# Tail of the last pair's FFN: hidden layer and GELU split into two half-width jobs across TensorE, ScalarE and VectorE

A Trainium2 kernel in raw Bass, reviewed for correctness before it was run.

## The reference

~~~python
import numpy as np
import jax
import jax.numpy as jnp
def _softmax(x, axis=-1):
    return jax.nn.softmax(x, axis=axis)
def _gelu(x):
    return jax.nn.gelu(x, approximate=True)
def _silu(x):
    return jax.nn.silu(x)
def _sigmoid(x):
    return jax.nn.sigmoid(x)
def _layernorm(x, axis=-1, eps=1e-05):
    m = jnp.mean(x, axis=axis, keepdims=True)
    v = jnp.var(x, axis=axis, keepdims=True)
    return (x - m) / jnp.sqrt(v + eps)
def _scatter_add(tgt, idx, src, axis=0):
    return tgt.at[idx].add(src)
def _segment_sum(src, seg, n):
    return jax.ops.segment_sum(src, seg, n)
kernel_name = 'mk_xattn_ffn_d1_seqx_r8_81d914'
def setup_inputs(seed: int=0):
    np.random.seed(seed)
    _w = jnp.asarray
    def _rec_inputs():
        import jax
        import jax.numpy as jnp
        _rk = jax.random.key(seed)
        x = -0.0002928 + 1 * jax.random.normal(jax.random.fold_in(_rk, 1), (8, 56, 128), jnp.float32)
        _lenS = 56 - jax.random.randint(jax.random.fold_in(_rk, 7), (8,), 0, max(1, 56 // 4) + 1, jnp.int32)
        _lenS2 = 1500 - jax.random.randint(jax.random.fold_in(_rk, 8), (8,), 0, max(1, 1500 // 4) + 1, jnp.int32)
        _ctx_1024P = jax.random.normal(jax.random.fold_in(_rk, 11), (8, 16, 128), jnp.float32)
        _ctx_1024c = jax.random.dirichlet(jax.random.fold_in(_rk, 511), 0.3 * jnp.ones((16,), jnp.float32), (8, 1500))
        _ctx_1024t = jnp.einsum('bsk,bkd->bsd', _ctx_1024c, _ctx_1024P)
        _ctx_1024t = _ctx_1024t * jax.lax.rsqrt(jnp.mean(jnp.square(_ctx_1024t)) + 1e-12) * 0.953939
        ctx_1024 = -1.39393e-06 + 0.999914 * (_ctx_1024t + 0.3 * jax.random.normal(jax.random.fold_in(_rk, 611), (8, 1500, 128), jnp.float32))
        _validS = jnp.arange(56)[None, :] < _lenS[:, None]
        _validS2 = jnp.arange(1500)[None, :] < _lenS2[:, None]
        _causal = jnp.tril(jnp.ones((56, 56), dtype=bool))
        mask_BxS_ik0 = jnp.where(jnp.broadcast_to(_validS[:, :], (8, 56)), 0, 1).astype(jnp.int32)
        return (x, ctx_1024, mask_BxS_ik0)
    x, ctx_1024, mask_BxS_ik0 = _rec_inputs()
    def _L0_xattn_setup():
        import jax, jax.numpy as jnp
        import numpy as np
        HEADS = 16
        DIM_HEAD = 64
        SCALE = DIM_HEAD ** (-0.5)
        MASK_NEG = 1000000.0
        def _split_heads(t):
            b, n, _ = t.shape
            return t.reshape(b, n, HEADS, DIM_HEAD).transpose(0, 2, 1, 3)
        key = jax.random.key(seed)
        ks = jax.random.split(key, 6)
        B, N, M, D = (2, 256, 256, 128)
        inner = HEADS * DIM_HEAD
        x = jax.random.normal(ks[0], (B, N, D), dtype=jnp.float32)
        context = jax.random.normal(ks[1], (B, M, D), dtype=jnp.float32)
        mask = jax.random.randint(ks[2], (B, N), 0, 2, dtype=jnp.int32)
        Wq = jax.random.normal(ks[3], (D, inner), dtype=jnp.float32) * D ** (-0.5)
        Wkv = jax.random.normal(ks[4], (D, 2 * inner), dtype=jnp.float32) * D ** (-0.5)
        Wout = jax.random.normal(ks[5], (inner, D), dtype=jnp.float32) * inner ** (-0.5)
        bout = jnp.zeros((D,), dtype=jnp.float32)
        return {'x': x, 'context': context, 'mask': mask, 'Wq': Wq, 'Wkv': Wkv, 'Wout': Wout, 'bout': bout}
    _L0_xattn_all = _L0_xattn_setup()
    _L0_xattn_in = {k: v for k, v in _L0_xattn_all.items() if k in ('Wq', 'Wkv', 'Wout', 'bout')}
    del _L0_xattn_all
    def _L0_ffn_setup():
        import jax, jax.numpy as jnp
        import numpy as np
        NUM_EXPERTS = 8
        D_MODEL = 128
        D_FF = 512
        BATCH, SEQ = (2, 512)
        key = jax.random.key(seed)
        k_x, k_w1, k_w2 = jax.random.split(key, 3)
        x = jax.random.normal(k_x, (BATCH, SEQ, D_MODEL), dtype=jnp.float32)
        w1 = jax.random.normal(k_w1, (NUM_EXPERTS, D_MODEL, D_FF), dtype=jnp.float32) * (1.0 / np.sqrt(D_MODEL))
        b1 = jnp.zeros((NUM_EXPERTS, D_FF), dtype=jnp.float32)
        w2 = jax.random.normal(k_w2, (NUM_EXPERTS, D_FF, D_MODEL), dtype=jnp.float32) * (1.0 / np.sqrt(D_FF))
        b2 = jnp.zeros((NUM_EXPERTS, D_MODEL), dtype=jnp.float32)
        return {'x': x, 'w1': w1, 'b1': b1, 'w2': w2, 'b2': b2}
    _L0_ffn_all = _L0_ffn_setup()
    _L0_ffn_in = {k: v for k, v in _L0_ffn_all.items() if k in ('w1', 'b1', 'w2', 'b2')}
    del _L0_ffn_all
    return {'x': x, 'ctx_1024': ctx_1024, 'mask_BxS_ik0': mask_BxS_ik0, 'L0_xattn_Wq': _L0_xattn_in['Wq'], 'L0_xattn_Wkv': _L0_xattn_in['Wkv'], 'L0_xattn_Wout': _L0_xattn_in['Wout'], 'L0_xattn_bout': _L0_xattn_in['bout'], 'L0_ffn_w1': _L0_ffn_in['w1'], 'L0_ffn_b1': _L0_ffn_in['b1'], 'L0_ffn_w2': _L0_ffn_in['w2'], 'L0_ffn_b2': _L0_ffn_in['b2']}
def reference(x, ctx_1024, mask_BxS_ik0, L0_xattn_Wq, L0_xattn_Wkv, L0_xattn_Wout, L0_xattn_bout, L0_ffn_w1, L0_ffn_b1, L0_ffn_w2, L0_ffn_b2):
    import jax
    import jax.numpy as jnp
    def _L0_xattn_ref(x, context, mask, Wq, Wkv, Wout, bout):
        import jax, jax.numpy as jnp
        import numpy as np
        HEADS = 16
        DIM_HEAD = 64
        SCALE = DIM_HEAD ** (-0.5)
        MASK_NEG = 1000000.0
        def _split_heads(t):
            b, n, _ = t.shape
            return t.reshape(b, n, HEADS, DIM_HEAD).transpose(0, 2, 1, 3)
        kv = context @ Wkv
        k, v = jnp.split(kv, 2, axis=-1)
        q = x @ Wq
        q, k, v = (_split_heads(q), _split_heads(k), _split_heads(v))
        dots = jnp.einsum('bhnd,bhmd->bhnm', q, k) * SCALE
        dots = dots - (1.0 - mask.astype(jnp.float32))[:, None, :, None] * MASK_NEG
        attn = jax.nn.softmax(dots, axis=-1)
        out = jnp.einsum('bhnm,bhmd->bhnd', attn, v)
        b, h, n, d = out.shape
        out = out.transpose(0, 2, 1, 3).reshape(b, n, h * d)
        return out @ Wout + bout
    def _L0_ffn_ref(x, w1, b1, w2, b2):
        import jax, jax.numpy as jnp
        import numpy as np
        NUM_EXPERTS = 8
        D_MODEL = 128
        D_FF = 512
        BATCH, SEQ = (2, 512)
        B, S, D = x.shape
        E = w1.shape[0]
        T = B * S // E
        tokens = x.reshape(E, T, D)
        h = jnp.einsum('etd,edf->etf', tokens, w1) + b1[:, None, :]
        h = jax.nn.gelu(h)
        y = jnp.einsum('etf,efd->etd', h, w2) + b2[:, None, :]
        return y.reshape(B, S, D)
    x = x + _L0_xattn_ref(_layernorm(x, axis=-1), ctx_1024, mask_BxS_ik0, L0_xattn_Wq, L0_xattn_Wkv, L0_xattn_Wout, L0_xattn_bout)
    x = x + _L0_ffn_ref(_layernorm(x, axis=-1), L0_ffn_w1, L0_ffn_b1, L0_ffn_w2, L0_ffn_b2)
    return x
_drawn_inputs = setup_inputs
def setup_inputs(seed=0):
    import zlib
    import numpy as np
    out = dict(_drawn_inputs(seed))
    spreads = {'L0_xattn_bout': (0.0, 0.1), 'L0_ffn_b1': (0.0, 0.1), 'L0_ffn_b2': (0.0, 0.1)}
    factors = {}
    for name, (base, spread) in spreads.items():
        noise = np.random.default_rng([zlib.crc32(name.encode()), seed]).standard_normal(out[name].shape)
        drawn = base * np.exp(spread * noise) if base else spread * noise
        out[name] = jnp.asarray(drawn.astype(out[name].dtype))
    for name, factor in factors.items():
        out[name] = (out[name] * factor).astype(out[name].dtype)
    return out
~~~

## The kernel before

This version passed the check below.

Parts that the change does not touch are left out, as marked.

~~~python
from contextlib import ExitStack
import concourse.bass as bass
from concourse import mybir
F32 = mybir.dt.float32
F32R = mybir.dt.float32r
I32 = mybir.dt.int32
ALU = mybir.AluOpType
ACT = mybir.ActivationFunctionType
AX = mybir.AxisListType
HEADS = 16
DIM_HEAD = 64
SCALE = DIM_HEAD ** -0.5
MASK_NEG = 1000000.0
LN_EPS = 1e-5
GELU_CUBIC = 0.044715
GELU_SLOPE = 2.0 * (2.0 / 3.141592653589793) ** 0.5
P = 128
class Batch:
    def __init__(self, i, off):
        self.i, self.off, self.parity = i, off, off % 2
    def at(self, c, k):
        if self.i is None:
# ... lines 23 to 49 left out
def xattn_ffn(nc, x_pairs, ctx, ctx_t, mask_q, wq_t, wk_t, wv_t, w_out, b_out, w1, b1_t, w2, b2, out):
    B, N, D = out.shape
    M = ctx.shape[1]
    E, _, FF = w1.shape
    TM = 12
    MT = M // TM
    Q = HEADS * N
    QT = Q // P
    CH = Q // 2
    KM = 3
    MC = M // KM
    PAIRS = B // 2
    ROUNDS = PAIRS - 1
    FT = FF // P
    HP = HEADS // 2
    TOK = 64
    CHAINS, RING, LAST_DMA = 3, 4, 8
    SUM_PARTS = [9, 1, 10, 2, 11]
    SUMS = len(SUM_PARTS)
    SPLIT = [2, 4, 6, 7, 8, 9]
    PV_ORDER = [0, 1, 2, 3, 5, 4, 6, 7, 8, 9, 10, 11]
    SPLITS, CTX_HI_AT = len(SPLIT), (5, 11)
    CTX_PARTS = [slice(0, 3), slice(3, 6)]
    assert D == P and MT * TM == M and QT * P == Q and MC * KM == M and E == B and LAST_DMA % CHAINS == CHAINS - 1
    REFINE_AT, ATT_N_AT, Z_AT = (3, 3), (4, 3), (6, 2)
    QK_HI_AT = (0, 0)
    MAX_AT = [
# ... lines 77 to 81 left out
    SUM_AT, Y_AT, ZT_AT, HID_AT, OUT_AT = (3, 0), (5, 2), (7, 2), (8, 1), (11, 2)
    SUM_DRAINED, SUM_LO_AT = (3, 2), (1, 3)
    FOLD_AT = [(3, 0), (3, 2)]
    FIRST_SHIFT_AT, SHIFT_AT = (0, 1), (TM - 2, 3)
    ADD_AT = {(10, 2): (0,), (11, 0): (1, 2)}
    ADD_LATE = (3, 4)
    LAST_ADD_AT = {(10, 0): (0, 1), (11, 0): (2, 3)}
    GELU_AT = (9, 1)
    BEHIND = 2
    assert all(len(m) == QT * KM and FIRST_SHIFT_AT < m[0] and m[-1] < (TM - 2, 0) for m in MAX_AT)
    FIRST_JOBS = 2 + 2 * QT * KM + 2 + 4 + 2
    ROUND_JOBS = 2 * (QT * KM + 2 + 2) + 4
    with ExitStack() as stack:
        def sb(name, shape, dt=F32):
            return stack.enter_context(nc.sbuf_tensor(name, shape, dt))
        def sem(name):
            return stack.enter_context(nc.semaphore(name))
# ... lines 99 to 155 left out
        ps_s = stack.enter_context(nc.psum_tensor("ps_s", [P, 2, 2, 512], F32))
        ps_a = stack.enter_context(nc.psum_tensor("ps_a", [P, 2, 512], F32))
        ps_x = stack.enter_context(nc.psum_tensor("ps_x", [P, 2, 512], F32))
# ... lines 159 to 188 left out
        def ex(t):
            return ex_all[:, t if t < CHAINS else CHAINS + (t - CHAINS) % RING, :]
        def ctx_split(b, part):
            if part == 1:
                return ctx_sb[0:MT, b.parity, 7:10, :]
# ... lines 194 to 197 left out
            return SPLIT[:-1] if b.off == B - 1 else SPLIT
        def buffer_free(n):
            return read_by(SPLIT[n - 2]) if n >= 2 else read_by(SPLIT[SPLITS - 2 + n]) - TM
        def summed(t):
            return 1 + (SUM_PARTS.index(t) if t else 0)
        def added_by_dma(eng, b, t):
            adds = LAST_DMA // CHAINS
            eng.wait_ge(ex_added[t % CHAINS], b.at(16 * adds, 16 * (t // CHAINS)))
        def half(t):
            return t.rearrange("p (c q) -> p c q", c=2)
        def folded_heads(w, n):
            return w[:, :, :].rearrange("p (j r) d -> p r j d", r=2)[:, n % 2, 4 * (n // 2):4 * (n // 2) + 4, :]
        def tokens_of(first, end):
            return xn_t[:, first:end, :].rearrange("p i (e n) -> p (i e) n", e=2)[:, :, 0:N]
        def later_bank(h):
            return ps_a[:, h % 2, 0:(B - 2) * N].rearrange("p (b n) -> p b n", n=N)
        def new_jobs():
            return Tally(ROUND_JOBS, ROUNDS)
        @block.sync
        def _(sp):
            sp.dma_start(x_tok[:, :, :], x_pairs).then_inc(x_in, 16)
            for half_in, j in zip(wqk_in, (0, HP // 2)):
                for w, w_t in enumerate((wq_t, wk_t)):
                    sp.dma_start(wqk_raw[:, w, j:j + HP // 2], w_t[:, j:j + HP // 2]).then_inc(half_in, 16)
            def load_ctxt(b):
                n = b.at(1, 0)
                wait(sp, ctxt_lo_ready, b.at(KM, 0))
                sp.dma_start(ctxt_raw[:, :], ctx_t[bass.ds(n, 1), :, :].rearrange("a d m -> d (a m)")).then_inc(ctxt_in, 16)
            def load_ctx(b):
                n = b.at(1, 0)
                wait(sp, pv_done, b.at(TM, -TM))
                sp.dma_start(ctx_sb[0:MT, b.parity, :, :], ctx[bass.ds(n, 1), :, :].rearrange("a (t p) d -> p (a t) d", t=TM)).then_inc(ctx_in[b.parity], 16)
            def load_batch(b):
                load_ctxt(b)
                load_ctx(b)
            def load_experts(i):
                sp.dma_start(w1_sb[:, :, :], w1[bass.ds(i * 2, 2), :, :].rearrange("e d f -> d e f")).then_inc(ffn_in, 16)
                for e in range(2):
                    sp.dma_start(w2_sb[:, e, :, :], w2[bass.ds(i * 2 + e, 1), :, :].rearrange("a (t p) d -> p (a t) d", p=P)).then_inc(ffn_in, 16)
            def store_batch(i, e):
                sp.dma_start(out[bass.ds(i * 2 + e, 1), :, :].rearrange("a n d -> (a n) d"),
                             out_sb[TOK * e:TOK * e + N, :]).then_inc(out_stored, 16)
            def store_pair(i, drained):
                sp.wait_ge(job_free, drained)
                for e in range(2):
                    store_batch(i, e)
                sp.wait_ge(out_stored, i * 32 + 32)
            load_ctxt(Batch(None, 0))
            sp.dma_start(mask_sb[:, :], mask_q).then_inc(small_in, 16)
            sp.dma_start(b1_sb[:, :], b1_t).then_inc(small_in, 16)
            sp.dma_start(b2_sb[:, :, :], b2).then_inc(small_in, 16)
            sp.dma_start(bout_sb[:, :], b_out).then_inc(small_in, 16)
            sp.dma_start(wvo_raw[:, 0], wv_t).then_inc(wvo_in, 16)
            sp.dma_start(wvo_raw[:, 1], w_out).then_inc(wvo_in, 16)
            load_ctx(Batch(None, 0))
            sp.wait_ge(zeros_ready, 1)
            sp.wait_ge(fold_drained, 4)
            sp.dma_start(ex_all[MT:P, :, :], ex_sum[0:P - MT, 1, :].unsqueeze(1).to_broadcast([P - MT, CHAINS + RING, Q])).then_inc(rows_cleared, 16)
            load_batch(Batch(None, 1))
            load_experts(0)
            load_batch(Batch(None, 2))
            with sp.Fori(0, ROUNDS - 1) as i:
                load_batch(Batch(i, 3))
                load_batch(Batch(i, 4))
                store_pair(i, i * ROUND_JOBS + FIRST_JOBS + ROUND_JOBS)
                load_experts(i + 1)
            load_batch(Batch(None, B - 1))
            store_pair(ROUNDS - 1, FIRST_JOBS + ROUNDS * ROUND_JOBS)
            load_experts(ROUNDS)
            for e, drained in enumerate((2 + 3 + 2 + 2, 2 + 4 + 2 + 4)):
                sp.wait_ge(job_free, FIRST_JOBS + ROUNDS * ROUND_JOBS + drained)
                store_batch(ROUNDS, e)
            sp.wait_ge(out_stored, 32 * PAIRS)
        @block.tensor
        def _(pe):
            jobs = new_jobs()
            def job():
                wait(pe, job_free, jobs.value(jobs.n - 1))
                bank = jobs.n % 2
                jobs.add()
                return ps_x[:, bank, :]
            def fold_pair(banks, raw, m, filled):
                for j in range(4):
                    cols = slice(j * P, (j + 1) * P)
                    for r, bank in enumerate(banks):
                        rows = slice(64 * r, 64 * r + 64)
                        mm = nc.tensor.matmul(bank[:, cols], raw[rows, 0, 4 * m + j, :], raw[rows, 1, 4 * m + j, :],
                                              start=True, stop=True)
                        if j == 3:
                            mm.then_inc(filled, 1)
            def fold_qk(m):
                wait(pe, fold_drained, 2 * m)
# ... lines 290 to 296 left out
            def queries(bank, j):
                for k in range(4):
                    mm = nc.tensor.matmul(bank[:, k * 2 * N:(k + 1) * 2 * N].rearrange("p (b n) -> p b n", n=N),
                                          w_qk[:, 4 * j + k, :], tokens_of(0, 1), start=True, stop=True)
                mm.then_inc(qk_filled, 1)
            def later_queries(h):
                wait(pe, later_drained, h - 1)
                nc.tensor.matmul(later_bank(h), w_qk[:, h, :], tokens_of(1, PAIRS), start=True, stop=True).then_inc(later_filled, 1)
            def scores(b, t, between):
                u = b.parity
# ... lines 307 to 366 left out
            def max_job(b, k, t):
                bank = job()
                u = b.parity
                nc.tensor.matmul(bank[:, 0:MC], qk_hi[:, u, t * P:(t + 1) * P], ctxt_hi[:, u, k * MC:(k + 1) * MC],
                                 start=True, stop=True).then_inc(job_ready, 1)
            def sum_jobs(b):
                pe.wait_ge(sum_lo_ready, b.at(1, 1))
                for c in range(2):
                    bank = job()
                    cols = slice(c * CH, (c + 1) * CH)
                    nc.tensor.matmul(bank[:, 0:CH], ones_r[0:MT, :], sum_hi[0:MT, cols], start=True, stop=False)
                    nc.tensor.matmul(bank[:, 0:CH], ones_r[0:MT, :], sum_lo[0:MT, cols], start=False, stop=True).then_inc(job_ready, 1)
            def last_sum_job(b, c):
                bank = job()
                pe.wait_ge(ex_summed, b.at(SUMS, SUMS + c))
                nc.tensor.matmul(bank[:, 0:CH], ones[0:MT, :], ex_sum[0:MT, b.parity, c * CH:(c + 1) * CH],
                                 start=True, stop=True).then_inc(job_ready, 1)
            def y_job(pair):
                bank = job()
                for h in range(HEADS):
                    if h == 0:
                        pe.wait_ge(att_n_ready, 1 + (pair.at_pair(1, 2) if pair.half is None else B - 1 + pair.half))
                    if h == HP and pair.half == 1:
                        pe.wait_ge(att_n_ready, 1 + B + 1)
# ... lines 391 to 394 left out
                    else:
                        mm = nc.tensor.matmul(bank[pair.tokens(), 0:D], att_n[:, h, pair.tokens()], w_vo[:, h, :],
                                              start=(h == 0), stop=(h == HEADS - 1))
                mm.then_inc(job_ready, 1)
            zt_drained = [None]
            def zt_job(pair):
                bank = job()
                pe.wait_ge(z_ready, pair.at_pair(1))
                tokens = pair.tokens()
                nc.tensor.transpose(bank[:, tokens], z[tokens, :], ident[tokens, tokens]).then_inc(job_ready, 1)
                zt_drained[0] = jobs.value()
            def hidden_job(pair):
                bank = job()
                pe.wait_ge(job_free, zt_drained[0])
                pe.wait_ge(ffn_in, pair.at_pair(1, 48))
                for e in pair.experts():
                    for f in range(FT):
                        g = e * FT + f
                        mm = nc.tensor.matmul(bank[:, g * TOK:(g + 1) * TOK], w1_sb[:, e, f * P:(f + 1) * P],
                                              z_t[:, e * TOK:(e + 1) * TOK], start=True, stop=True)
                mm.then_inc(job_ready, 1)
            def out_job(pair):
                bank = job()
                pe.wait_ge(gelu_ready, pair.at_pair(1))
                for f in range(FT):
                    for e in pair.experts():
                        mm = nc.tensor.matmul(bank[e * TOK:(e + 1) * TOK, 0:D], hid[:, e * FT + f, :], w2_sb[:, e, f, :],
                                              start=(f == 0), stop=(f == FT - 1))
                mm.then_inc(job_ready, 1)
            def shift_jobs():
                for _ in range(2):
                    c = jobs.n % 2
                    shift_rows(job()[:, 0:CH], P, c, start=True).then_inc(job_ready, 1)
            def iteration(b, prepare=True, pair=None):
                def jobs_at(at):
                    if b.off == 0 and at == FIRST_SHIFT_AT:
                        shift_jobs()
                    if prepare and at == SHIFT_AT:
                        pe.wait_ge(shift_ready, b.later(1).at(1, 1))
                        shift_jobs()
                    if b.off == 0 and at in FOLD_AT:
                        fold_vo_jobs(FOLD_AT.index(at))
                    if b.off > 0 and at == SUM_AT:
                        sum_jobs(b.later(-1))
                    if prepare and at in MAX_AT[b.parity]:
                        k, t = divmod(MAX_AT[b.parity].index(at), QT)
                        if t == 0:
                            pe.wait_ge(ctxt_hi_in[k], b.at(16, 16))
# ... lines 443 to 451 left out
                for t in range(TM):
# ... lines 453 to 460 left out
                    jobs_at((t, 3))
            def xnt_job(first, end, step):
                bank = job()
                pe.wait_ge(xn_ready, step)
                for i in range(first, end):
                    mm = nc.tensor.transpose(bank[:, (i - first) * P:(i - first + 1) * P], xn_tok[:, i, :], ident[:, :])
                mm.then_inc(job_ready, 1)
            def keep_clock(n):
                for _ in range(n):
# ... lines 470 to 475 left out
            xnt_job(0, 1, 1)
            pe.wait_ge(job_free, jobs.value())
            maxima = 0
            def next_max():
# ... lines 480 to 496 left out
            for j in (2, 3):
                first_queries(j)
                next_max()
            pe.wait_ge(job_free, xnt_jobs)
            for h in range(HEADS):
                next_max()
                if h < HEADS - BEHIND:
                    later_queries(h)
            assert maxima == QT * KM
            iteration(Batch(None, 0))
            with pe.Fori(0, ROUNDS) as i:
                jobs.enter(i)
                iteration(Batch(i, 1))
                iteration(Batch(i, 2), pair=Pair(i))
            jobs.leave()
            last = Batch(None, B - 1)
            iteration(last, prepare=False, pair=Pair(None, ROUNDS, half=0))
            for c in range(2):
                last_sum_job(last, c)
            for c in range(2):
                last_probs_ctx(last, c)
            pair = Pair(None, ROUNDS, half=1)
            y_job(pair)
            out_job(Pair(None, ROUNDS, half=0))
            keep_clock(4)
            zt_job(pair)
            hidden_job(pair)
            keep_clock(8)
            out_job(pair)
        @block.scalar
        def _(act):
            jobs = new_jobs()
            steps = Tally(2 * 2 + 1 + 1, ROUNDS)
            def exponentials(b, t):
                src = ps_s[0:MT, t % 2, :, 0:CH]
                act.wait_ge(scores_ready, b.at(TM, t + 1))
                if b.i is None and b.off == 0 and t == 0:
                    act.wait_ge(rows_cleared, 16)
                if t < CHAINS:
                    wait(act, ex_summed, b.at(SUMS, summed(t) - SUMS))
                elif t < CHAINS + RING:
                    before = max(s for s in range(CHAINS, TM) if (s - t) % RING == 0)
                    wait(act, pv_done, b.at(TM, read_by(before) - TM))
                    if before > LAST_DMA:
                        wait(act, ex_summed, b.at(SUMS, summed(before) - SUMS))
                else:
                    act.wait_ge(pv_done, b.at(TM, read_by(t - RING)))
                    added_by_dma(act, b, t - RING)
                if b.off == B - 1 and t == TM - 1:
                    for c in range(2):
                        nc.scalar.activation(ex(t)[0:MT, c * CH:(c + 1) * CH], ps_s[0:MT, t % 2, c, 0:CH], ACT.Exp,
                                             scale=SCALE).then_inc(ex_ready, 1)
                    return
                nc.scalar.activation(half(ex(t)[0:MT, :]), src, ACT.Exp, scale=SCALE).then_inc(ex_ready, 1)
            def ex_high_part(b, n):
                t = SPLIT[n]
                act.wait_ge(ex_ready, b.at(TM, t + 1))
                wait(act, pv_done, b.at(TM, buffer_free(n)))
                nc.scalar.copy(ex_hi[0:MT, n % 2, :], ex(t)[0:MT, :]).then_inc(ex_hi_ready, 1)
            def ctx_high_part(b, part):
                act.wait_ge(ctx_in[b.parity], b.at_every_other(16, 16))
                nc.scalar.copy(ctx_hi[0:MT, b.parity, CTX_PARTS[part], :], ctx_split(b, part)).then_inc(ctx_hi_ready[part], 1)
            def seed(b, t):
                act.wait_ge(ex_ready, b.at(TM, t - 1))
                nc.scalar.copy(ps_s[0:MT, t % 2, :, 0:CH], half(shift_row[0:MT, b.parity, :])).then_inc(seeded, 1)
            def first_seed(b):
                act.wait_ge(job_ready, jobs.value())
                act.wait_ge(ex_ready, b.at(TM, -1))
                nc.scalar.copy(ps_s[0:MT, 0, :, 0:CH], ps_x[0:MT, :, 0:CH]).then_inc(seeded, 1)
                nc.scalar.copy(half(shift_row[:, b.parity, :]), ps_x[:, :, 0:CH]).then_inc(job_free, 2)
            def att_out(b):
                act.wait_ge(pv_done, b.at(TM, TM))
                act.wait_ge(att_n_ready, b.at(1, 1))
                nc.scalar.copy(half(att[:, :]), ps_a[:, :, 0:CH]).then_inc(att_ready, 1)
            def sum_high_part(b):
                act.wait_ge(ex_summed, b.at(SUMS, SUMS))
                nc.scalar.copy(sum_hi[0:MT, :], ex_sum[0:MT, b.parity, :]).then_inc(sum_hi_ready, 1)
            def inverse_sums(b):
                act.wait_ge(att_n_ready, b.at(1, 1))
                logs = []
                def logarithm(c):
                    n = jobs.n
                    jobs.add()
                    act.wait_ge(job_ready, jobs.value(n + 1))
                    nc.scalar.activation(log_sum[:, c * CH:(c + 1) * CH], ps_x[:, n % 2, 0:CH], ACT.Ln).then_inc(act_step, 1)
                    logs.append(steps.add())
                def inverse(c):
                    cols = slice(c * CH, (c + 1) * CH)
                    act.wait_ge(act_step, logs[c])
                    nc.scalar.activation(inv_sum[:, cols], log_sum[:, cols], ACT.Exp, scale=-1.0).then_inc(inv_ready, 1)
                logarithm(0)
                if b.off == B - 1:
                    inverse(0)
                    logarithm(1)
                else:
                    logarithm(1)
                    inverse(0)
                inverse(1)
            def inverse_std(rows, first, end, value):
                act.wait_ge(var_ready, value)
                nc.scalar.activation(logv[rows, first:end], veps[rows, first:end], ACT.Ln).then_inc(act_step, 1)
                act.wait_ge(act_step, steps.add())
                nc.scalar.activation(rstd0[rows, first:end], logv[rows, first:end], ACT.Exp, scale=-0.5).then_inc(rstd_ready, 1)
            def gelu_exp(pair):
                act.wait_ge(gelu_in_ready, pair.at_pair(1))
                g = pair.tokens(2 * FT)
                nc.scalar.activation(hid_e[:, g, :], hid_u[:, g, :], ACT.Exp, scale=-GELU_SLOPE).then_inc(gelu_exp_ready, 1)
            def gelu_sigmoid(pair):
                act.wait_ge(gelu_capped, pair.at_pair(1))
                g = pair.tokens(2 * FT)
                nc.scalar.activation(hid_e[:, g, :], hid_u[:, g, :], ACT.Ln, bias=1.0).then_inc(act_step, 1)
                act.wait_ge(act_step, steps.add())
                nc.scalar.activation(hid_u[:, g, :], hid_e[:, g, :], ACT.Exp, scale=-1.0).then_inc(sigmoid_ready, 1)
            def iteration(b, prepare=True, pair=None):
                first = b.i is None and b.off == 0
                for t in range(TM):
                    if t == SUM_AT[0] and b.off > 0:
                        jobs.n += sum(at < SUM_AT for at in MAX_AT[b.parity]) if prepare else 0
                        inverse_sums(b.later(-1))
                        jobs.n += sum(at > SUM_AT for at in MAX_AT[b.parity]) if prepare else 0
                        jobs.n += 3 if pair is not None else 0
                    if pair is not None:
                        if t == Y_AT[0] + 1:
                            inverse_std(pair.tokens(), 0, 1, pair.at_pair(3))
                        if t == GELU_AT[0]:
                            gelu_exp(pair)
# ... lines 623 to 625 left out
                    if t + 2 < TM:
                        if t == 0 and first:
                            jobs.n += 2
                            act.wait_ge(job_free, jobs.value())
                        seed(b, t + 2)
                    elif prepare:
# ... lines 632 to 634 left out
                        else:
                            act.wait_ge(job_free, jobs.value())
                            seed(b.later(1), 1)
                    if t == 0 and b.off > 0:
# ... lines 639 to 670 left out
            drain_queries(2)
            drain_queries(3)
            for h in range(HEADS):
                drain_later_queries(h)
            jobs.n = 2 + QT * KM
            iteration(Batch(None, 0))
            with act.Fori(0, ROUNDS) as i:
                jobs.enter(i)
                steps.enter(i)
                iteration(Batch(i, 1))
                iteration(Batch(i, 2), pair=Pair(i))
            jobs.leave()
            steps.leave()
            last = Batch(None, B - 1)
            iteration(last, prepare=False, pair=Pair(None, ROUNDS, half=0))
            inverse_sums(last)
            pair = Pair(None, ROUNDS, half=1)
            inverse_std(pair.tokens(), 0, 1, pair.at_pair(3))
            gelu_exp(pair)
            gelu_sigmoid(pair)
        @block.vector
        def _(dve):
            jobs = new_jobs()
            steps = Tally(2 * (3 + 1) + 3 + 2 + 1, ROUNDS)
            drained = [None]
            def step(ins):
                ins.then_inc(vec_step, 1)
                dve.wait_ge(vec_step, steps.add())
            def filled():
                n = jobs.n
                dve.wait_ge(job_ready, jobs.value(n + 1))
                jobs.add()
                return ps_x[:, n % 2, :]
            def add_to_sum(b, n):
                t = SUM_PARTS[n]
                dst = ex_sum[0:MT, b.parity, :]
                left = ex(0)[0:MT, :] if n == 0 else dst
                if n == 0:
# ... lines 709 to 727 left out
            def max_part(k, t):
                nc.vector.tensor_reduce(chunk_max[:, k, t:t + 1], filled()[:, 0:MC], AX.X, ALU.max).then_inc(job_free, 1)
            def shifts(b):
                dve.wait_ge(job_free, jobs.value())
                step(nc.vector.tensor_reduce(row_max[:, 0, :], chunk_max[:, :, :].rearrange("p k t -> p t k"), AX.X, ALU.max))
                pen = negpen[:, b.off * QT:(b.off + 1) * QT] if b.i is None else negpen[:, bass.ds(b.at(QT, 0), QT)]
# ... lines 734 to 737 left out
                nc.vector.tensor_tensor(shift_diag[:, :, :],
                                        ident8[:, :].unsqueeze(1).to_broadcast([P, QT, P]),
                                        row_max[:, 2, :].unsqueeze(2).to_broadcast([P, QT, P]), ALU.mult).then_inc(shift_ready, 1)
            def ctxt_hi_chunk(b, k):
                dve.wait_ge(ctxt_in, b.at(16, 16))
# ... lines 743 to 769 left out
            def refine_rstd(rows, first, end, value):
                c = slice(first, end)
                dve.wait_ge(rstd_ready, value)
                step(nc.vector.tensor_tensor(corr[rows, c], veps[rows, c], rstd0[rows, c], ALU.mult))
                step(nc.vector.tensor_tensor(rstd[rows, c], corr[rows, c], rstd0[rows, c], ALU.mult))
                step(nc.vector.tensor_scalar(corr[rows, c], rstd[rows, c], -0.5, 1.5, ALU.mult, ALU.add))
                step(nc.vector.tensor_tensor(rstd[rows, c], corr[rows, c], rstd0[rows, c], ALU.mult))
            def refine_rstd_of_pair(r, value):
                dve.wait_ge(rstd_ready, value)
                step(nc.vector.scalar_tensor_tensor(out=corr[r, 0:1], in0=half_veps[r, 0:1], scalar=rstd0[r, 0:1], in1=rstd0[r, 0:1],
                                                    op0=ALU.mult, op1=ALU.mult))
                step(nc.vector.scalar_tensor_tensor(out=rstd[r, 0:1], in0=corr[r, 0:1], scalar=1.5, in1=rstd0[r, 0:1],
                                                    op0=ALU.add, op1=ALU.mult))
            def residual(pair):
                r = pair.tokens()
                bank = filled()
                if pair.half is not None:
                    other = slice(TOK * (1 - pair.half), TOK * (1 - pair.half) + TOK)
                    step(nc.vector.tensor_tensor(x1[r, :], bank[r, 0:D], pair.pick(x_tok)[r], ALU.add))
                    nc.vector.tensor_tensor(x1[r, :], bank[other, 0:D], x1[r, :], ALU.add).then_inc(job_free, 1)
                else:
                    nc.vector.tensor_tensor(x1[r, :], bank[r, 0:D], pair.pick(x_tok)[r], ALU.add).then_inc(job_free, 1)
                dve.wait_ge(job_free, jobs.value())
                step(nc.vector.bn_stats(stats[r, 0, :], x1[r, :]))
                nc.vector.tensor_tensor(x2[r, :], x1[r, :], pair.pick(b2_sb)[r], ALU.add)
# ... lines 795 to 797 left out
            def normalise(pair):
                r = pair.tokens()
                refine_rstd_of_pair(r, pair.at_pair(3))
                nc.vector.tensor_scalar(z[r, :], x1[r, :], meanvar[r, 0, 0:1], rstd[r, 0:1], ALU.subtract, ALU.mult).then_inc(z_ready, 1)
            def z_transposed(pair):
                r = pair.tokens()
                nc.vector.tensor_copy(z_t[:, r], filled()[:, r]).then_inc(job_free, 1)
            def hidden(pair):
                bank = filled().rearrange("p (g n) -> p g n", n=TOK)
                n = 2 * FT
                g = pair.tokens(n)
                b1 = b1_sb[:, pair.off * n:(pair.off + 1) * n] if pair.i is None else b1_sb[:, bass.ds(pair.i * n, n)]
                nc.vector.tensor_tensor(hid[:, g, :], bank[:, g, :], b1.unsqueeze(2).to_broadcast([P, n, TOK])[:, g, :],
                                        ALU.add).then_inc(job_free, 1)
                dve.wait_ge(job_free, jobs.value())
                step(nc.vector.scalar_tensor_tensor(out=hid_e[:, g, :], in0=hid[:, g, :], scalar=GELU_CUBIC, in1=hid[:, g, :],
                                                    op0=ALU.mult, op1=ALU.mult))
                nc.vector.scalar_tensor_tensor(out=hid_u[:, g, :], in0=hid_e[:, g, :], scalar=1.0, in1=hid[:, g, :],
                                               op0=ALU.add, op1=ALU.mult).then_inc(gelu_in_ready, 1)
            def gelu_cap(pair):
                dve.wait_ge(gelu_exp_ready, pair.at_pair(1))
                g = pair.tokens(2 * FT)
                nc.vector.tensor_scalar(hid_u[:, g, :], hid_e[:, g, :], 2.0 ** 63, None, ALU.min).then_inc(gelu_capped, 1)
            def gelu(pair):
                dve.wait_ge(sigmoid_ready, pair.at_pair(1))
                g = pair.tokens(2 * FT)
                nc.vector.tensor_tensor(hid[:, g, :], hid[:, g, :], hid_u[:, g, :], ALU.mult).then_inc(gelu_ready, 1)
            def output(pair):
                r = pair.tokens()
                nc.vector.tensor_tensor(out_sb[r, :], filled()[r, 0:D], x2[r, :], ALU.add).then_inc(job_free, 1)
            def folded(n):
                nc.vector.tensor_copy(folded_heads(w_vo, n), filled().rearrange("p (j d) -> p j d", d=P)).then_inc(job_free, 1)
            def xn_transposed(first, end):
                nc.vector.tensor_copy(xn_t[:, first:end, :].rearrange("p i n -> p (i n)"),
                                      filled()[:, 0:(end - first) * P]).then_inc(job_free, 1)
            def shift_copies(b):
                for _ in range(2):
                    c = jobs.n % 2
                    nc.vector.tensor_copy(shift_row[:, b.parity, c * CH:(c + 1) * CH], filled()[:, 0:CH]).then_inc(job_free, 1)
            def sum_low_part(b):
                dve.wait_ge(sum_hi_ready, b.at(1, 1))
                nc.vector.tensor_tensor(sum_lo[0:MT, :], ex_sum[0:MT, b.parity, :], sum_hi[0:MT, :].bitcast(F32),
                                        ALU.subtract).then_inc(sum_lo_ready, 1)
            def iteration(b, prepare=True, pair=None):
                def drain(at):
                    if b.off == 0 and at == FIRST_SHIFT_AT:
# ... lines 844 to 902 left out
            def statistics(first, end):
# ... lines 904 to 907 left out
                for i in range(first, end):
                    nc.vector.bn_aggr(meanvar[:, i, :], stats[:, i, :]).then_inc(vec_step, 1)
                    steps.add()
                dve.wait_ge(vec_step, steps.value())
                nc.vector.tensor_scalar(veps[:, first:end], meanvar[:, first:end, 1], LN_EPS, None, ALU.add).then_inc(var_ready, 1)
            def norm_x(first, end, value):
                refine_rstd(slice(0, P), first, end, value)
                for i in range(first, end):
# ... lines 916 to 942 left out
            with dve.Fori(0, ROUNDS) as i:
                jobs.enter(i)
                steps.enter(i)
                iteration(Batch(i, 1))
                iteration(Batch(i, 2), pair=Pair(i))
            jobs.leave()
            steps.leave()
            last = Batch(None, B - 1)
            iteration(last, prepare=False, pair=Pair(None, ROUNDS, half=0))
            for c in range(2):
                drain_sum(last, c)
                refine_inverse(c * HP, (c + 1) * HP)
                normalise_last(last, c)
            pair = Pair(None, ROUNDS, half=1)
            residual(pair)
            output(Pair(None, ROUNDS, half=0))
            normalise(pair)
            z_transposed(pair)
            hidden(pair)
            gelu_cap(pair)
            gelu(pair)
            output(pair)
        @block.gpsimd
        def _(pool):
            def qk_lo_chunk(b, c):
                if b.i is None and b.off == 0:
                    pool.wait_ge(qk_drained, 2 * (c + 1))
                else:
                    pool.wait_ge(qk_hi_ready, b.at(1, 0))
                cols = slice(c * CH, (c + 1) * CH)
                nc.gpsimd.tensor_tensor(qk_lo[:, b.parity, cols], b.pick(qk)[:, cols], qk_hi[:, b.parity, cols].bitcast(F32),
                                        ALU.subtract).then_inc(qk_lo_ready, 1)
            def ctxt_hi_load(b):
                wait(pool, scores_ready, b.at(TM, -TM))
                for k in range(KM):
                    cols = slice(k * MC, (k + 1) * MC)
                    pool.sem_inc(load_may_go, 1)
                    pool.dma_start(ctxt_hi[:, b.parity, cols],
                                   ctx_t[bass.ds(b.at(1, 0), 1), :, cols].rearrange("a d m -> d (a m)")).then_inc(ctxt_hi_in[k], 16)
# ... lines 982 to 990 left out
            def add_by_dma(b, t):
# ... lines 992 to 997 left out
                pool.dma_start(ex(t % CHAINS), ex(t), accum_op=ALU.add).then_inc(ex_added[t % CHAINS], 16)
            def ctx_low_part(b, part):
                tiles = CTX_PARTS[part]
                pool.wait_ge(ctx_hi_ready[part], b.at(1, 1))
                nc.gpsimd.tensor_tensor(ctx_lo[0:MT, b.parity, tiles, :], ctx_split(b, part),
                                        ctx_hi[0:MT, b.parity, tiles, :].bitcast(F32), ALU.subtract).then_inc(ctx_lo_ready[part], 1)
            def iteration(b, prepare=True):
                if prepare:
                    ctxt_hi_load(b.later(1))
                for t in range(TM):
# ... lines 1008 to 1011 left out
                    if b.off == 0 and t == FOLD_AT[-1][0] + 2:
                        pool.wait_ge(job_free, FIRST_JOBS - 2 - sum(at > FOLD_AT[-1] for at in MAX_AT[0]))
                        nc.gpsimd.memset(att_n[:, :, :], 0.0).then_inc(att_n_ready, 1)
                    if prepare and t == 2:
# ... lines 1016 to 1056 left out
def kernel(x, ctx_1024, mask_BxS_ik0, L0_xattn_Wq, L0_xattn_Wkv, L0_xattn_Wout, L0_xattn_bout,
# ... lines 1058 to 1064 left out
    B, N, D = x.shape
# ... lines 1066 to 1068 left out
    mask_q = np.tile(mask, (1, HEADS)).reshape(B, -1, P).transpose(2, 0, 1).reshape(P, -1)
# ... lines 1070 to 1083 left out
    args = [nc.dram_tensor(k, a.shape, mybir.dt.from_np(a.dtype), kind="ExternalInput").ap() for k, a in arrays.items()]
    out = nc.dram_tensor("out_y", (B, N, D), F32, kind="ExternalOutput").ap()
# ... lines 1086 to 1089 left out
~~~

## The change

After the last batch nothing is left to overlap with, so the final FFN runs as one serial chain: hidden matmuls, bias, GELU on two engines, output matmul. The change cuts the second expert's hidden layer into two parts of two 128-wide tiles each, every part with its own PSUM job. VectorE and ScalarE can then work on different parts at the same time, and the output matmul starts on the first two tiles while the last two finish GELU. The final store's drain count grows by one for the extra job.

~~~diff
--- before.py
+++ after.py
@@ -212,8 +212,11 @@
         def later_bank(h):
             return ps_a[:, h % 2, 0:(B - 2) * N].rearrange("p (b n) -> p b n", n=N)
         def new_jobs():
             return Tally(ROUND_JOBS, ROUNDS)
+        def last_part(pair, c):
+            first = pair.half * FT + c * FT // 2
+            return slice(first, first + FT // 2)
         @block.sync
         def _(sp):
             sp.dma_start(x_tok[:, :, :], x_pairs).then_inc(x_in, 16)
             for half_in, j in zip(wqk_in, (0, HP // 2)):
@@ -263,9 +266,9 @@
                 load_experts(i + 1)
             load_batch(Batch(None, B - 1))
             store_pair(ROUNDS - 1, FIRST_JOBS + ROUNDS * ROUND_JOBS)
             load_experts(ROUNDS)
-            for e, drained in enumerate((2 + 3 + 2 + 2, 2 + 4 + 2 + 4)):
+            for e, drained in enumerate((2 + 3 + 2 + 2, 2 + 4 + 2 + 5)):
                 sp.wait_ge(job_free, FIRST_JOBS + ROUNDS * ROUND_JOBS + drained)
                 store_batch(ROUNDS, e)
             sp.wait_ge(out_stored, 32 * PAIRS)
         @block.tensor
@@ -420,8 +423,28 @@
                     for e in pair.experts():
                         mm = nc.tensor.matmul(bank[e * TOK:(e + 1) * TOK, 0:D], hid[:, e * FT + f, :], w2_sb[:, e, f, :],
                                               start=(f == 0), stop=(f == FT - 1))
                 mm.then_inc(job_ready, 1)
+            def last_hidden_jobs(pair):
+                e = pair.half
+                pe.wait_ge(job_free, zt_drained[0])
+                pe.wait_ge(ffn_in, pair.at_pair(1, 48))
+                for c in range(2):
+                    bank = job()
+                    for f in range(c * FT // 2, (c + 1) * FT // 2):
+                        g = e * FT + f
+                        mm = nc.tensor.matmul(bank[:, g * TOK:(g + 1) * TOK], w1_sb[:, e, f * P:(f + 1) * P],
+                                              z_t[:, e * TOK:(e + 1) * TOK], start=True, stop=True)
+                    mm.then_inc(job_ready, 1)
+            def last_out_job(pair):
+                bank = job()
+                e = pair.half
+                for f in range(FT):
+                    if f % (FT // 2) == 0:
+                        pe.wait_ge(gelu_ready, pair.at_pair(1) + f // (FT // 2))
+                    mm = nc.tensor.matmul(bank[e * TOK:(e + 1) * TOK, 0:D], hid[:, e * FT + f, :], w2_sb[:, e, f, :],
+                                          start=(f == 0), stop=(f == FT - 1))
+                mm.then_inc(job_ready, 1)
             def shift_jobs():
                 for _ in range(2):
                     c = jobs.n % 2
                     shift_rows(job()[:, 0:CH], P, c, start=True).then_inc(job_ready, 1)
@@ -519,11 +542,11 @@
             y_job(pair)
             out_job(Pair(None, ROUNDS, half=0))
             keep_clock(4)
             zt_job(pair)
-            hidden_job(pair)
+            last_hidden_jobs(pair)
             keep_clock(8)
-            out_job(pair)
+            last_out_job(pair)
         @block.scalar
         def _(act):
             jobs = new_jobs()
             steps = Tally(2 * 2 + 1 + 1, ROUNDS)
@@ -600,8 +623,27 @@
             def gelu_exp(pair):
                 act.wait_ge(gelu_in_ready, pair.at_pair(1))
                 g = pair.tokens(2 * FT)
                 nc.scalar.activation(hid_e[:, g, :], hid_u[:, g, :], ACT.Exp, scale=-GELU_SLOPE).then_inc(gelu_exp_ready, 1)
+            def last_gelu(pair):
+                part = [last_part(pair, c) for c in range(2)]
+                def first_exp(c):
+                    act.wait_ge(gelu_in_ready, pair.at_pair(1) + c)
+                    nc.scalar.activation(hid_e[:, part[c], :], hid_u[:, part[c], :], ACT.Exp,
+                                         scale=-GELU_SLOPE).then_inc(gelu_exp_ready, 1)
+                def logarithm(c):
+                    act.wait_ge(gelu_capped, pair.at_pair(1) + c)
+                    nc.scalar.activation(hid_e[:, part[c], :], hid_u[:, part[c], :], ACT.Ln, bias=1.0).then_inc(act_step, 1)
+                    return steps.add()
+                def sigmoid(c, value):
+                    act.wait_ge(act_step, value)
+                    nc.scalar.activation(hid_u[:, part[c], :], hid_e[:, part[c], :], ACT.Exp, scale=-1.0).then_inc(sigmoid_ready, 1)
+                first_exp(0)
+                value = logarithm(0)
+                first_exp(1)
+                sigmoid(0, value)
+                value = logarithm(1)
+                sigmoid(1, value)
             def gelu_sigmoid(pair):
                 act.wait_ge(gelu_capped, pair.at_pair(1))
                 g = pair.tokens(2 * FT)
                 nc.scalar.activation(hid_e[:, g, :], hid_u[:, g, :], ACT.Ln, bias=1.0).then_inc(act_step, 1)
@@ -685,10 +727,9 @@
             iteration(last, prepare=False, pair=Pair(None, ROUNDS, half=0))
             inverse_sums(last)
             pair = Pair(None, ROUNDS, half=1)
             inverse_std(pair.tokens(), 0, 1, pair.at_pair(3))
-            gelu_exp(pair)
-            gelu_sigmoid(pair)
+            last_gelu(pair)
         @block.vector
         def _(dve):
             jobs = new_jobs()
             steps = Tally(2 * (3 + 1) + 3 + 2 + 1, ROUNDS)
@@ -821,8 +862,42 @@
             def gelu(pair):
                 dve.wait_ge(sigmoid_ready, pair.at_pair(1))
                 g = pair.tokens(2 * FT)
                 nc.vector.tensor_tensor(hid[:, g, :], hid[:, g, :], hid_u[:, g, :], ALU.mult).then_inc(gelu_ready, 1)
+            def last_hidden_and_gelu(pair):
+                part = [last_part(pair, c) for c in range(2)]
+                n = 2 * FT
+                b1 = b1_sb[:, pair.off * n:(pair.off + 1) * n].unsqueeze(2).to_broadcast([P, n, TOK])
+                def biased(c):
+                    bank = filled().rearrange("p (g n) -> p g n", n=TOK)
+                    g = part[c]
+                    nc.vector.tensor_tensor(hid[:, g, :], bank[:, g, :], b1[:, g, :], ALU.add).then_inc(job_free, 1)
+                    return jobs.value()
+                def squared(c, taken):
+                    g = part[c]
+                    dve.wait_ge(job_free, taken)
+                    step(nc.vector.scalar_tensor_tensor(out=hid_e[:, g, :], in0=hid[:, g, :], scalar=GELU_CUBIC,
+                                                        in1=hid[:, g, :], op0=ALU.mult, op1=ALU.mult))
+                def argument(c):
+                    g = part[c]
+                    nc.vector.scalar_tensor_tensor(out=hid_u[:, g, :], in0=hid_e[:, g, :], scalar=1.0, in1=hid[:, g, :],
+                                                   op0=ALU.add, op1=ALU.mult).then_inc(gelu_in_ready, 1)
+                def capped(c):
+                    g = part[c]
+                    dve.wait_ge(gelu_exp_ready, pair.at_pair(1) + c)
+                    nc.vector.tensor_scalar(hid_u[:, g, :], hid_e[:, g, :], 2.0 ** 63, None, ALU.min).then_inc(gelu_capped, 1)
+                def product(c):
+                    g = part[c]
+                    dve.wait_ge(sigmoid_ready, pair.at_pair(1) + c)
+                    nc.vector.tensor_tensor(hid[:, g, :], hid[:, g, :], hid_u[:, g, :], ALU.mult).then_inc(gelu_ready, 1)
+                squared(0, biased(0))
+                argument(0)
+                squared(1, biased(1))
+                capped(0)
+                argument(1)
+                capped(1)
+                product(0)
+                product(1)
             def output(pair):
                 r = pair.tokens()
                 nc.vector.tensor_tensor(out_sb[r, :], filled()[r, 0:D], x2[r, :], ALU.add).then_inc(job_free, 1)
             def folded(n):
@@ -957,11 +1032,9 @@
             residual(pair)
             output(Pair(None, ROUNDS, half=0))
             normalise(pair)
             z_transposed(pair)
-            hidden(pair)
-            gelu_cap(pair)
-            gelu(pair)
+            last_hidden_and_gelu(pair)
             output(pair)
         @block.gpsimd
         def _(pool):
             def qk_lo_chunk(b, c):
~~~

## The check

The check is the build for the chip, then a run in the instruction-level simulator with its race detector on. The run must end, and the outputs must be finite and agree with the reference within bounds. The ways it can end:

A. it passes
B. a data race: two accesses to the same memory (SBUF, PSUM or DRAM) that nothing orders, a PSUM bank conflict among them
C. a semaphore race: a wait that different increments can meet, or an increment or clear that is not ordered with a wait and can change what the wait sees
D. deadlock or hang: instructions wait on each other for ever, whether the build finds the cycle, the simulator stops, or the run times out
E. NaN or inf turns up in an output or on the way
F. wrong values: finite, but they differ from the reference by more than the check allows
G. a read of memory that was never written or still holds another tile's data, or an access out of bounds
H. the build refuses the kernel: no space, an operand or instruction that the hardware rules do not allow, or a check of the builder such as low-precision accumulation
I. the chip stops the program with an error

## The review, before the run

**PSUM jobs and banks.** Number the tail jobs of `ps_x` as y=k, out0=k+1, zt=k+2, hid0=k+3, hid1=k+4, out1=k+5.
- `job()` waits for `jobs.value(jobs.n - 1)`, so each job waits until the job two before it, in the same bank, is drained.
- hid1 reuses zt's bank. `pe.wait_ge(job_free, zt_drained[0])` has already covered that bank.
- out1 reuses hid0's bank and waits for k+4 drains. The fourth tail drain is the `biased(0)` increment.
- VectorE drains in the same order: residual, output, z_transposed, biased(0), biased(1), output. PE and VectorE parities therefore agree.
- While VectorE reads hid0, PE writes hid1 in the other bank.

**Indices.** FT=4 and half=1.
- `last_part` gives slices 4:6 and 6:8.
- PE writes g=4+f, with f in range(0,2) and then range(2,4), so the columns are 256..383 of one bank and 384..511 of the other.
- `biased(c)` reads exactly those columns, so nothing unwritten is read.
- The bias slice and broadcast match `hidden` for `pair.i is None`.

**Store count.** The old value 2+4+2+4=12 was 2 sums, 3 jobs of the first half, 2 last sums and 5 tail jobs. There are now 6 tail jobs, so 13 = 2+4+2+5. The first store's 9 ends at out0, before the split, and stays right.

**GELU semaphores.** The old waits at `pair.at_pair(1)` named the last half's only increment; call it v. Each of `gelu_in_ready`, `gelu_exp_ready`, `gelu_capped`, `sigmoid_ready` and `gelu_ready` now gets two increments, v and v+1. Each is waited on at `+ c`, or at `+ f // (FT // 2)` on PE. All increments of one semaphore come from one engine in program order, so a wait for v cannot be met by part 1 alone.

**Deadlock.**
- VectorE runs argument(0), squared(1), capped(0), argument(1), capped(1), product(0), product(1).
- ScalarE runs first_exp(0), logarithm(0), first_exp(1), sigmoid(0), logarithm(1), sigmoid(1).
- capped(0) needs first_exp(0), which needs argument(0).
- first_exp(1) needs argument(1), which comes after capped(0) and does not wait on ScalarE itself.
- capped(1) needs first_exp(1), and logarithm(1) needs capped(1).
- The products come last. There is no cycle.
- hid1 does not depend on GELU, so PE cannot block `biased(1)`.

**Buffers per part.**
- `hid_e`: squared writes it and `step` fences that write. argument reads it before `gelu_in_ready`, then first_exp overwrites it. capped reads it before `gelu_capped`, then logarithm overwrites it.
- `hid_u`: argument writes, first_exp reads, and capped overwrites after `gelu_exp_ready`. logarithm reads, and sigmoid overwrites after `act.wait_ge(act_step, value)`.
- first_exp(1) between logarithm(0) and sigmoid(0) adds no `act_step`, so the saved value stays exact.
- `hid`: the biased write is fenced by `dve.wait_ge(job_free, taken)`. PE may read tiles 4 and 5 while product(1) writes tiles 6 and 7, which are disjoint bytes.

**Output accumulation.** The group pauses at f=2 for the second wait. `start` is set only at f=0, and no other group opens in that bank meanwhile. As the Trainium skill's "PSUM — Partial Sum Buffer" describes, the bits stay set until another first matmul on that bank and quadrant, so the sum continues correctly.

**Transitive ordering.** `out_sb` reuse still runs from `out_stored` through `load_experts(ROUNDS)` to the `ffn_in` wait, which `last_hidden_jobs` keeps. `w1_sb`, `w2_sb` and `z_t` have the same fences as before.

**Numerics.** The same operations run on the same elements and the accumulation order over f is unchanged. Exp and Ln were already interleaved.

**Least trusted place.** The body of `keep_clock` is not shown, and `keep_clock(8)` now runs while both hidden banks may be undrained. If it wrote the next job's `ps_x` bank, it would hit hid0. But `keep_clock(4)` already follows out0 while y's bank may still be in use by `residual`. That version passed, so such a target is ruled out, and an older PSUM tensor keeps its earlier ordering.

Chances: A 93%, B 2.5%, C 1%, D 1.5%, E 0.3%, F 0.7%, G 0.4%, H 0.5%, I 0.1%.

Forecast: A.

## The result

The version passed the check.

## An earlier try

An earlier version of this change failed with a data race:

~~~text
RaceCondition: Single-core race (core 0)
WRITE(out_sb) without proper synchronization with prior op READ(out_sb) that updates out_stored to 128, but this WRITE only waited on out_stored >= 96. The prior op is SDMA packets on HWDGE queue of SP (qSPDynamicHW) engines 0,1,2,3,4,5,6,7,8,9,10,11,12,13 (#47 on engine 0).
Prior Instruction I-172 :  SP DMACopy wait:S[job_free]>=226 out=[dt.float32@out_y_set+50176:[[128, 56], [1, 128]]] in=[dt.float32@out_sb_set+8192:[[128, 56], [1, 128]]] queue=qSPDynamicHW mode=Copy oob_is_err=True cce_op=AluOpType.bypass single_packet=False ant_dge_precooked=True  update:S[out_stored]+=16
Current Instruction I-3056 : DVE TensorTensor wait:S[job_ready]>=227 out=[dt.float32@out_sb_set+8192:[[128, 64], [1, 128]]] in=[dt.float32@ps_x_set+65536:[[1024, 64], [1, 128]], dt.float32@x2_set+8192:[[128, 64], [1, 128]]] op=AluOpType.add  update:S[job_free]++1
~~~

From that version to this one:

~~~diff
--- before.py
+++ after.py
@@ -261,19 +261,19 @@
             load_batch(Batch(None, 2))
             with sp.Fori(0, ROUNDS - 1) as i:
                 load_batch(Batch(i, 3))
                 load_batch(Batch(i, 4))
                 store_pair(i, i * ROUND_JOBS + FIRST_JOBS + ROUND_JOBS)
                 load_experts(i + 1)
             load_batch(Batch(None, B - 1))
             store_pair(ROUNDS - 1, FIRST_JOBS + ROUNDS * ROUND_JOBS)
             load_experts(ROUNDS)
-            for e, drained in enumerate((2 + 3 + 2 + 2, 2 + 4 + 2 + 4)):
+            for e, drained in enumerate((2 + 3 + 2 + 2, 2 + 4 + 2 + 5)):
                 sp.wait_ge(job_free, FIRST_JOBS + ROUNDS * ROUND_JOBS + drained)
                 store_batch(ROUNDS, e)
             sp.wait_ge(out_stored, 32 * PAIRS)
         @block.tensor
         def _(pe):
             jobs = new_jobs()
             def job():
                 wait(pe, job_free, jobs.value(jobs.n - 1))
                 bank = jobs.n % 2
@@ -866,21 +866,21 @@
             def last_hidden_and_gelu(pair):
                 part = [last_part(pair, c) for c in range(2)]
                 n = 2 * FT
                 b1 = b1_sb[:, pair.off * n:(pair.off + 1) * n].unsqueeze(2).to_broadcast([P, n, TOK])
                 def biased(c):
                     bank = filled().rearrange("p (g n) -> p g n", n=TOK)
                     g = part[c]
                     nc.vector.tensor_tensor(hid[:, g, :], bank[:, g, :], b1[:, g, :], ALU.add).then_inc(job_free, 1)
                     return jobs.value()
-                def squared(c, drained):
+                def squared(c, taken):
                     g = part[c]
-                    dve.wait_ge(job_free, drained)
+                    dve.wait_ge(job_free, taken)
                     step(nc.vector.scalar_tensor_tensor(out=hid_e[:, g, :], in0=hid[:, g, :], scalar=GELU_CUBIC,
                                                         in1=hid[:, g, :], op0=ALU.mult, op1=ALU.mult))
                 def argument(c):
                     g = part[c]
                     nc.vector.scalar_tensor_tensor(out=hid_u[:, g, :], in0=hid_e[:, g, :], scalar=1.0, in1=hid[:, g, :],
                                                    op0=ALU.add, op1=ALU.mult).then_inc(gelu_in_ready, 1)
                 def capped(c):
                     g = part[c]
                     dve.wait_ge(gelu_exp_ready, pair.at_pair(1) + c)
~~~

## Which parts matter

Each of these was run through the same check:

- the change without its part at lines 424 to 525 (from `def shift_jobs():`) of the kernel before: deadlocked ("DeadlockException: Deadlock detected! / simulate(): machine quiescent with 28 timeline(s) still parked — deadlock: /   core 0 I-1545: parked on DeviceAcquire { device: Engine { engine: PE, component: WAIT_STAGE }, role: OTHER, parts: DeviceParts { mask: 65535, mode: 0 } }")
- the change without its part at lines 825 to 963 (from `def output(pair):`) of the kernel before: deadlocked ("DeadlockException: Deadlock detected! / simulate(): machine quiescent with 27 timeline(s) still parked — deadlock: /   core 0 I-1546: parked on DeviceAcquire { device: Engine { engine: PE, component: WAIT_STAGE }, role: OTHER, parts: DeviceParts { mask: 65535, mode: 0 } }")

## Why

The change adds one PSUM job to the tail, so PE, VectorE and the store must agree on six tail jobs instead of five, and ScalarE must follow the two GELU parts. The number that carries most risk is the last store's.

**Store threshold.** `FIRST_JOBS` is 2+42+2+4+2 = 52 and `ROUND_JOBS` is 54, so `FIRST_JOBS + ROUNDS * ROUND_JOBS` is 52+162 = 214. After it come 2 sum jobs, 3 jobs of the first half and 2 last sum jobs. The last y is therefore job 222, the first half's output 223, zt 224, the two hidden parts 225 and 226, and the last output 227.

`2 + 4 + 2 + 5` makes SP wait for 227. The earlier try kept `2 + 4 + 2 + 4`, so its store waited for 226, which is now the drain of `biased(1)`.

The race report shows exactly that. The store has `wait:S[job_free]>=226`, and the write that comes later has `wait:S[job_ready]>=227`. Nothing ordered the store's read of `out_sb` with that write. The other edit between the two versions only renames a parameter.

The report also says the write waited on `out_stored >= 96`. That is 32 times three stored pairs, so the older ordering of `out_sb` survived the change.

**Banks.** Job 226 takes the bank of zt, job 224, and the wait on `zt_drained[0]` covers it. Job 227 takes the bank of job 225, and `wait(pe, job_free, jobs.value(jobs.n - 1))` asks for 225 drains, the increment of `biased(0)`. VectorE reads one hidden bank while PE writes the other.

**PE and VectorE must split together.** In the run without the PE part, PE issues `hidden_job` and then `out_job`, which waits on `gelu_ready` before its matmuls and its `job_ready` increment. VectorE comes to `biased(1)` before `product(0)`. `biased(1)` needs the 226th `job_ready`, which is then `out_job`'s own increment, and `out_job` needs `product(0)`. Each waits for the other, and the run deadlocked.

In the run without the VectorE part, ScalarE's order is `first_exp(0)`, `logarithm(0)`, `first_exp(1)`, `sigmoid(0)`. VectorE's order is `hidden`, `gelu_cap`, `gelu`. `first_exp(1)` waits for a second `gelu_in_ready`, which `hidden` never gives. `sigmoid(0)` stands behind it, `gelu` waits for `sigmoid_ready`, and PE waits for `gelu_ready`. SP would also never reach 227, since only 226 drains exist.

**GELU handshake.** In the full version each of the five semaphores gets two increments for the last half, from one engine in program order, and each part waits at `+ c`, or on PE at `+ f // (FT // 2)`. `argument(1)` follows `capped(0)`, whose own wait is met by `first_exp(0)`, and no wait in the two printed orders points forward. Waiting at the bare `pair.at_pair(1)` for part 1 would let it start on part 0's signal (not run).

**Shared buffers.** Each `hid_e` and `hid_u` part passes between the engines by those semaphores. `act.wait_ge(act_step, value)` orders `sigmoid(c)` after its own logarithm. PE may read `hid` tiles 4 and 5 while `product(1)` writes 6 and 7, which do not overlap.

**Not settled.** The deadlock messages name a parked PE instruction and no semaphore, so both chains are read from the code. No run leaves out the ScalarE part alone. The body of `keep_clock` is not printed; the pass is the evidence for it.

## On a chip

The pass says nothing about time: whether the two-part GELU is faster depends on fixed costs, and the Trainium skill's "ScalarE: Activation LUTs" gives each ACTIVATE a cost of its own, of which there are now six instead of three, and prices any switch of table set. No hardware run is shown, so accuracy on the chip is open as well.

## The review in hindsight

The forecast was right. The deciding step was the recount under "Store count": "There are now 6 tail jobs, so 13 = 2+4+2+5". That is the number the earlier try had wrong, and the review rebuilt it from the job list instead of accepting the edited constant.

The deadlock section set out both engines' orders and noted that "hid1 does not depend on GELU, so PE cannot block `biased(1)`". The run without the PE part, read with the code, shows why that matters: there the 226th job is the output job, which does depend on GELU.

The claim on transitive ordering, from `out_stored` through `load_experts(ROUNDS)` to `ffn_in`, fits the race report's `out_stored >= 96`, though the report does not name the path.

The review gave the least trust to `keep_clock`, whose body it could not see, which was fair once the store threshold had been recounted. The earlier try's failure sat in that threshold, a hand-written sum that no printed assert ties to the job lists. The argument about `keep_clock` supposes that both calls write the same kind of target, which the printed code cannot confirm.

## What to carry to other kernels

When a change adds or removes a job on a counted semaphore, recount every absolute threshold on it, stores on other queues included. A threshold one too low can let the store read its buffer before the last write; the earlier try's race report shows the two unordered.

When a stage is split in two, every engine of the handshake must follow the new counts: here leaving out the PE part or the VectorE part each ended in a deadlock. Write the engines' orders side by side, and check that every second wait has a second increment that does not stand behind it.
